# A change to a kernel

A Trainium2 kernel in Tile for eight cores. Each change is traced through the code before it is run; then its result is given, and at the end why.

## The inputs

From the reference program:

~~~python
kernel_name = 'mk_adj_ffn_d1_adj_r2_0c1cb7'
~~~

The reference program's inputs, by name, type and shape, before any split over the cores:

~~~text
x: bfloat16 [8192, 128]
adj: bfloat16 [8192, 8192]
L0_gnn_W: bfloat16 [128, 128]
L0_ffn_W_fx: bfloat16 [512, 128]
L0_ffn_b_fx: bfloat16 [512]
L0_ffn_W_x: bfloat16 [512, 128]
L0_ffn_b_x: bfloat16 [512]
L0_ffn_W_slice: bfloat16 [64, 64]
L0_ffn_b_slice: bfloat16 [64]
L0_ffn_temperature: bfloat16 [1, 8, 1, 1]
L0_ffn_hy_in_w: bfloat16 [1168, 512]
L0_ffn_hy_conv_w: bfloat16 [640, 3]
L0_ffn_hy_conv_b: bfloat16 [640]
L0_ffn_hy_dt_bias: bfloat16 [8]
L0_ffn_hy_A_log: bfloat16 [8]
L0_ffn_hy_D: bfloat16 [8]
L0_ffn_hy_fcD_w: bfloat16 [8, 512]
L0_ffn_hy_norm_w: bfloat16 [512]
L0_ffn_hy_out_w: bfloat16 [512, 512]
L0_ffn_out_w: bfloat16 [128, 512]
L0_ffn_out_b: bfloat16 [128]
~~~

## The kernel

This version passes the check below.

~~~python
import numpy as np
import concourse.bass as bass
import concourse.tile as tile
from concourse import mybir
B = mybir.dt.bfloat16
F = mybir.dt.float32
U = mybir.dt.uint32
ACT = mybir.ActivationFunctionType
ALU = mybir.AluOpType
AX = mybir.AxisListType
GROUPS = [list(range(8))]
def input_shard_spec():
    rows = ("core_a", "core_b", "hbm")
    return {"x": (rows, None), "adj": (rows, None)}
def _consts():
    p = np.arange(128)
    ident = np.eye(128)
    e4 = (p[:, None] % 32 == np.arange(32)[None, :])
    half = p // 64
    r = p % 64
    same = half[:, None] == half[None, :]
    fw = half == 0
    lm = same & np.where(fw[:, None], r[:, None] > r[None, :], r[:, None] < r[None, :])
    t = np.arange(64)
    rm = np.where(fw[:, None], r[:, None] <= t[None, :] - 1, r[:, None] >= t[None, :] + 1)
    id2 = r[:, None] == t[None, :]
    sel = np.zeros((128, 128))
    sel[0] = 1
    sel[32] = 1
    parts = [ident, e4, lm, rm, same, id2, sel]
    offs, o = [], 0
    for a in parts:
        offs.append((o, o + a.shape[1]))
        o += a.shape[1]
    return np.concatenate([a.astype(np.float32) for a in parts], axis=1), offs
def kernel(tc, ins, outs):
    nc = tc.nc
    w = {k[7:] if k.startswith("L0_ffn_") else k: v for k, v in ins.items()}
    x, adj, out = ins["x"], ins["adj"], outs[0]
    cnp, offs = _consts()
    NCON = cnp.shape[1]
    ctab = nc.inline_tensor(np.ascontiguousarray(cnp))
    KB = 1024
    with (
        tc.sbuf_pool(name="const", bufs=1) as cp,
        tc.sbuf_pool(name="keep", bufs=1) as kp,
        tc.sbuf_pool(name="big", bufs=1) as bigp,
        tc.sbuf_pool(name="stg", bufs=5) as stg,
        tc.psum_pool(name="psy", bufs=1) as psy,
        tc.psum_pool(name="psw", bufs=4) as psw,
        tc.psum_pool(name="psd", bufs=1) as psd,
    ):
        nc.scalar.preload_act_table_set("natural_log_exp_and_others")
        Sall = [kp.tile([128, 8, 128], B, name=f"Sall{t}") for t in range(8)]
        Urecv = kp.tile([128, 8, 264], B, name="Urecv")
        AT = [bigp.tile([128, 32, 128], U, name=f"AT{t}", offset=16 * KB * t) for t in range(8)]
        adjv = adj.rearrange("(q p t) (R s c) -> t q s p R c", q=4, p=32, t=8, R=8, s=4)
        stages = {}
        def issue(g):
            t, q = g // 4, g % 4
            st = stg.tile([128, 2048], B, name="st")
            stages[g] = st
            for s in range(4):
                pool = s == 3 or (s == 1 and q == 0)
                eng = nc.gpsimd if pool else nc.sync
                eng.dma_start(out=st[32 * s:32 * s + 32, :].rearrange("p (R c) -> p R c", R=8), in_=adjv[t, q, s])
        xo = kp.tile([128, 8, 128], B, name="xo")
        nc.scalar.dma_start(out=xo[:], in_=x.rearrange("(p t) d -> p t d", t=8))
        con = cp.tile([128, NCON], F, name="con")
        nc.scalar.dma_start(out=con[:], in_=ctab[:, :])
        for g in range(4):
            issue(g)
        conb = cp.tile([128, NCON], B, name="conb")
        def cf(i):
            return con[:, offs[i][0]:offs[i][1]]
        def cb(i):
            return conb[:, offs[i][0]:offs[i][1]]
        identb, e4f, lmf, rmf, rmb = cb(0), cf(1), cf(2), cf(3), cb(3)
        samef, id2f, selb = cf(4), cf(5), cb(6)
        onesb = cp.tile([128, 128], B, name="onesb")
        nc.vector.memset(onesb[:], 1.0)
        onesf = cp.tile([128, 1], F, name="onesf")
        nc.vector.memset(onesf[:], 1.0)
        o32 = cp.tile([128, 1], F, name="o32")
        nc.vector.memset(o32[:], 1.0 / 32)
        r512 = cp.tile([128, 1], B, name="r512")
        nc.vector.memset(r512[:], 1.0 / 512)
        epsb = cp.tile([128, 1], F, name="epsb")
        nc.vector.memset(epsb[:], 1e-5)
        cm = tc.collective(replica_groups=GROUPS, shared_outs=[s[:] for s in Sall] + [Urecv[:]], sems=9)
        cc = cm.__enter__()
        mv1 = kp.tile([128, 8, 2], F, name="mv1")
        for t in range(8):
            bs = cp.tile([128, 6], F, name="bs", bufs=2)
            nc.vector.bn_stats(bs[:], xo[:, t, :])
            nc.vector.bn_aggr(mv1[:, t, :], bs[:])
        nc.vector.tensor_copy(conb[:], con[:])
        negid = cp.tile([128, 128], B, name="negid")
        nc.vector.tensor_scalar(out=negid[:], in0=cf(0), scalar1=-1.0, scalar2=None, op0=ALU.mult)
        lr1 = kp.tile([128, 8], F, name="lr1")
        nc.scalar.activation(lr1[:], mv1[:, :, 1], ACT.Ln, bias=epsb[:])
        nc.vector.tensor_scalar(out=lr1[:], in0=lr1[:], scalar1=-0.5, scalar2=None, op0=ALU.mult)
        def load(name, shape, ap, eng=None):
            tl = cp.tile(shape, B, name=name)
            (eng or nc.gpsimd).dma_start(out=tl[:], in_=ap)
            return tl
        W = {}
        def row(ap, n):
            return ap.rearrange("(o c) -> o c", o=1)
        loads = [
            ("Wn", [128, 128], ins["L0_gnn_W"][:, :]),
            ("wx", [128, 4, 128], w["W_x"].rearrange("(k p) d -> p k d", p=128)),
            ("ws2", [64, 2, 64], w["W_slice"][:, :].unsqueeze(1).to_broadcast([64, 2, 64])),
            ("tmpb", [128, 8], w["temperature"].rearrange("a h b c -> (a b) (h c)").to_broadcast([128, 8])),
            ("bxc", [128, 4], w["b_x"].rearrange("(k p) -> p k", p=128)),
            ("bsl", [1, 2, 64], row(w["b_slice"], 64).unsqueeze(1).to_broadcast([1, 2, 64])),
            ("wfx", [128, 4, 128], w["W_fx"].rearrange("(k p) d -> p k d", p=128)),
            ("bfx", [128, 512], row(w["b_fx"], 512).to_broadcast([128, 512])),
            ("obr", [128, 128], row(w["out_b"], 128).to_broadcast([128, 128])),
            ("ow", [128, 512], w["out_w"][:, :]),
            ("fcn", [8, 512], w["hy_fcD_w"][:, :]),
            ("nwb", [128, 4], w["hy_norm_w"].rearrange("(k p) -> p k", p=128)),
            ("cwx", [128, 4, 3], w["hy_conv_w"][0:512, :].rearrange("(k p) t -> p k t", p=128)),
            ("cwy", [64, 2, 3], w["hy_conv_w"][512:640, :].rearrange("(k p) t -> p k t", p=64)),
            ("convb", [1, 640], row(w["hy_conv_b"], 640)),
            ("dtb", [1, 8], row(w["hy_dt_bias"], 8)),
            ("drow", [1, 8], row(w["hy_D"], 8)),
            ("alog", [128, 8], row(w["hy_A_log"], 8).to_broadcast([128, 8])),
        ]
        def emit_loads(n):
            for _ in range(n):
                if loads:
                    nm, shp, ap = loads.pop(0)
                    W[nm] = load(nm, shp, ap)
        WT = cp.tile([128, 128], B, name="WT")
        Wl = cp.tile([128, 8, 64], B, name="Wl")
        bcr = cp.tile([128, 512], B, name="bcr")
        WfxT = cp.tile([128, 4, 128], B, name="WfxT")
        owbd = cp.tile([128, 4, 2, 128], B, name="owbd")
        wsbd = cp.tile([128, 2, 64], B, name="wsbd")
        rtemp = cp.tile([128, 8], F, name="rtemp")
        fc8 = cp.tile([128, 4, 8], B, name="fc8")
        nwf = cp.tile([128, 4], F, name="nwf")
        cwf = cp.tile([128, 6, 3], F, name="cwf")
        drep = cp.tile([1, 8, 64], B, name="drep")
        Arow = cp.tile([128, 8], F, name="Arow")
        dia = cp.tile([128, 6, 3, 128], B, name="dia")
        def prep_f():
            for k in range(6):
                pn = 128 if k < 4 else 64
                nc.gpsimd.tensor_tensor(out=dia[0:pn, k, :, 0:pn], in0=identb[0:pn, 0:pn].unsqueeze(1).to_broadcast([pn, 3, pn]),
                                        in1=cwf[0:pn, k, :].unsqueeze(2).to_broadcast([pn, 3, pn]), op=ALU.mult)
        def prep_a():
            pw = psw.tile([128, 1024], B, name="pw", tag="w")
            nc.tensor.transpose(pw[:, 0:128], W["Wn"][:], identb)
            nc.tensor.transpose(pw[:, 128:192], W["ws2"][:].rearrange("p a b -> p (a b)"), identb[0:64, 0:64])
            nc.scalar.copy(WT[:], pw[:, 0:128])
            nc.gpsimd.memset(wsbd[:], 0.0)
            for a in range(2):
                nc.scalar.copy(wsbd[64 * a:64 * a + 64, a, :], pw[64 * a:64 * a + 64, 128:192])
            nc.vector.tensor_scalar(out=rtemp[:], in0=W["tmpb"][:], scalar1=1e-6, scalar2=None, op0=ALU.max)
            nc.vector.reciprocal(rtemp[:], rtemp[:])
        def prep_b():
            wsf = wsbd[:].rearrange("p a g -> p (a g)")
            pwl = psw.tile([128, 512], F, name="pwl", tag="w")
            for j in range(4):
                nc.tensor.matmul(pwl[:, 128 * j:128 * j + 128], W["wx"][:, j, :], wsf, start=True, stop=True, skip_group_check=True)
            nc.vector.tensor_tensor(out=Wl[:], in0=pwl[:].rearrange("p (h g) -> p h g", h=8), in1=rtemp[:].unsqueeze(2).to_broadcast([128, 8, 64]), op=ALU.mult)
        def prep_c():
            wsf = wsbd[:].rearrange("p a g -> p (a g)")
            pbc = psw.tile([128, 512], F, name="pbc", tag="w")
            for j in range(4):
                nc.tensor.matmul(pbc[0:1, 128 * j:128 * j + 128], W["bxc"][:, j:j + 1], wsf, start=True, stop=False, skip_group_check=True)
                nc.tensor.matmul(pbc[0:1, 128 * j:128 * j + 128], onesb[0:1, 0:1], W["bsl"][:].rearrange("p a g -> p (a g)"), start=False, stop=True, skip_group_check=True)
            bcf = cp.tile([1, 8, 64], F, name="bcf")
            nc.vector.tensor_tensor(out=bcf[:], in0=pbc[0:1, :].rearrange("p (h g) -> p h g", h=8), in1=rtemp[0:1, :].unsqueeze(2).to_broadcast([1, 8, 64]), op=ALU.mult)
            nc.gpsimd.memset(bcr[:], 0.0)
            bcf2 = bcf[:].rearrange("p h g -> p (h g)")
            nc.gpsimd.tensor_copy(bcr[0:1, :], bcf2)
            nc.gpsimd.tensor_tensor(out=bcr[32:33, :], in0=bcf2, in1=bcr[0:1, :], op=ALU.subtract)
        def prep_d():
            pw = psw.tile([128, 1024], B, name="pw", tag="w")
            for k in range(4):
                nc.tensor.transpose(pw[:, 128 * k:128 * k + 128], W["wfx"][:, k, :], identb)
            nc.scalar.copy(WfxT[:].rearrange("p k d -> p (k d)"), pw[:, 0:512])
        def prep_e():
            pw = psw.tile([128, 1024], B, name="pw", tag="w")
            for k in range(4):
                nc.tensor.transpose(pw[:, 128 * k:128 * k + 128], W["ow"][:, 128 * k:128 * k + 128], identb)
            for k in range(4):
                nc.tensor.transpose(pw[:, 512 + 8 * k:520 + 8 * k], W["fcn"][:, 128 * k:128 * k + 128], identb[0:8, 0:8])
            nc.gpsimd.memset(owbd[:], 0.0)
            for a in range(2):
                nc.scalar.copy(owbd[64 * a:64 * a + 64, :, a, :], pw[64 * a:64 * a + 64, 0:512].rearrange("p (k d) -> p k d", k=4))
            nc.scalar.copy(fc8[:].rearrange("p k h -> p (k h)"), pw[:, 512:544])
            nc.gpsimd.tensor_copy(nwf[:], W["nwb"][:])
            nc.gpsimd.tensor_copy(cwf[:, 0:4, :], W["cwx"][:])
            nc.gpsimd.tensor_copy(cwf[0:64, 4:6, :], W["cwy"][:])
            nc.gpsimd.tensor_copy(drep[:], W["drow"][:].unsqueeze(2).to_broadcast([1, 8, 64]))
            nc.vector.tensor_scalar(out=Arow[:], in0=W["alog"][:], scalar1=80.0, scalar2=None, op0=ALU.min)
            nc.scalar.activation(Arow[:], Arow[:], ACT.Exp)
        yps = [psy.tile([128, 512], F, name=f"yps{h}") for h in range(2)]
        dis = kp.tile([128, 8], F, name="dis")
        ldg = kp.tile([128, 8], F, name="ldg")
        def mm(i, tj, R):
            nc.tensor.matmul(yps[i // 4][:, 128 * (i % 4):128 * (i % 4) + 128], Sall[tj][:, R, :],
                             AT[i][:].bitcast(B).rearrange("p k (i r) -> p k i r", r=2)[:, 4 * R + tj // 2, :, tj % 2],
                             start=False, stop=False, skip_group_check=True)
        for t in range(8):
            degp = kp.tile([128, 2], F, name="degp", bufs=2)
            dps = psd.tile([128, 1], F, name="dps")
            for q in range(4):
                g = 4 * t + q
                if g + 4 < 32:
                    issue(g + 4)
                if t == 7 and q == 1:
                    for R in range(8):
                        for i in range(7):
                            mm(i, 6, R)
                st = stages.pop(g)
                if q < 2:
                    j1 = kp.tile([128, 2048], B, name="j1")
                    nc.scalar.activation(j1[:], st[:], ACT.Copy, accum_out=degp[:, q:q + 1])
                nc.vector.transpose(AT[t][:, :, 32 * q:32 * q + 32].rearrange("p (R b) i -> p R b i", b=4),
                                    st[:].bitcast(U).rearrange("p (R i b) -> p R b i", R=8, b=4))
                if q < 2:
                    nc.tensor.matmul(dps[32 * q:32 * q + 32, :], e4f, degp[:, q:q + 1], start=True, stop=True)
                else:
                    psr = psd.tile([128, 128], F, name="stp", tag="stp")
                    for m in range(4):
                        for c in range(4):
                            nc.tensor.matmul(psr[32 * c:32 * c + 32, :], onesb[:, 0:32], AT[t][:, 8 * c + 2 * m:8 * c + 2 * m + 2, 32 * q:32 * q + 32].bitcast(B),
                                             start=(m == 0), stop=(m == 3), skip_group_check=True)
                    rq = kp.tile([128, 32], F, name="rq", bufs=2)
                    nc.vector.tensor_reduce(out=rq[:], in_=psr[:].rearrange("p (k i r) -> p i k r", k=2, r=2), op=ALU.add, axis=AX.XY)
                    nc.tensor.matmul(dps[32 * q:32 * q + 32, :], rq[:], o32[:], start=True, stop=True)
            nc.scalar.activation(ldg[:, t:t + 1], dps[:], ACT.Ln, bias=onesf[:])
            rsd = kp.tile([128, 1], F, name="rsd", bufs=2)
            nc.scalar.activation(rsd[:], ldg[:, t:t + 1], ACT.Exp, scale=-0.5, bias=lr1[:, t:t + 1])
            S = kp.tile([128, 128], B, name="S", bufs=2)
            nc.vector.tensor_scalar(out=S[:], in0=xo[:, t, :], scalar1=mv1[:, t, 0:1], scalar2=rsd[:], op0=ALU.subtract, op1=ALU.mult)
            inc = cc.remote_dma_broadcast_einops(Sall[t][:], S[:], remote_sem=cc.sems[t], repeat="R p f -> S p R f")
            cc.wait_inc(cc.sems[t], inc, acquire=[Sall[t][:]])
            if t < 7:
                emit_loads(4)
            if t == 3:
                prep_a()
            elif t == 4:
                prep_b()
                prep_c()
            elif t == 5:
                prep_d()
            elif t == 6:
                prep_e()
            nc.tensor.matmul(yps[t // 4][:, 128 * (t % 4):128 * (t % 4) + 128], S[:], identb,
                             start=(t % 4 == 0), stop=False, skip_group_check=True)
            for tj in range(t):
                if tj == t - 1 and t < 7:
                    continue
                for R in range(8):
                    mm(t, tj, R)
            if 0 < t < 7:
                for R in range(8):
                    for i in range(t + 1):
                        mm(i, t - 1, R)
        nc.scalar.activation(dis[:], ldg[:], ACT.Exp, scale=-0.5)
        inst = []
        for k0, n in ((0, 4), (4, 4)):
            s_ = stg.tile([128, 4, 512], B, name="wst", tag="st")
            nc.gpsimd.dma_start(out=s_[:, 0:n, :], in_=w["hy_in_w"][128 * k0:128 * (k0 + n), :].rearrange("(k p) c -> p k c", p=128))
            inst.append(s_)
        s_ = stg.tile([128, 4, 512], B, name="wst", tag="st")
        nc.gpsimd.dma_start(out=s_[:, 0, :], in_=w["hy_in_w"][1024:1152, :])
        nc.gpsimd.dma_start(out=s_[0:16, 1, :], in_=w["hy_in_w"][1152:1168, :])
        inst.append(s_)
        hyo = stg.tile([128, 4, 512], B, name="wst", tag="st")
        nc.gpsimd.dma_start(out=hyo[:], in_=w["hy_out_w"].rearrange("(k p) c -> p k c", p=128))
        prep_f()
        off = [0]
        def bt(shape, dt, name):
            sz = {B: 2, F: 4}[dt]
            n = sz
            for s_ in shape[1:]:
                n *= s_
            o_ = off[0]
            off[0] += (n + 31) // 32 * 32
            return bigp.tile(shape, dt, name=name, offset=o_)
        def ring(n, shape, dt, name):
            tl = [bt(shape, dt, f"{name}{i}") for i in range(n)]
            return lambda i: tl[i % n]
        yTr = ring(3, [128, 128], B, "yT")
        rlr = ring(3, [128, 128], F, "rl")
        x1 = [bt([128, 128], F, f"x1_{t}") for t in range(8)]
        xn2 = [bt([128, 128], B, f"xn2_{t}") for t in range(8)]
        xTr = ring(8, [128, 128], B, "xT")
        if off[0] > 16 * KB:
            raise AssertionError(off[0])
        off[0] = 16 * KB
        exr = ring(3, [128, 8, 64], B, "ex")
        sw = [bt([128, 512], B, f"sw{t}") for t in range(8)]
        off[0] = 32 * KB
        inwT = [bt([128, 4, 1024 if a == 0 else 144], B, f"inwT{a}") for a in range(2)]
        off[0] = 48 * KB
        swT = bt([128, 4, 8, 128], B, "swT")
        st_sb = bt([128, 512], B, "st_sb")
        Us = bt([128, 264], B, "Us")
        off[0] = 64 * KB
        Fm = bt([128, 4, 2, 512], B, "Fm")
        off[0] = 80 * KB
        x1b = bt([128, 8, 128], F, "x1b")
        os_ = bt([128, 8, 128], B, "os_")
        stp = psd.tile([128, 512], F, name="stp", tag="stp")
        pu = psd.tile([128, 260], F, name="dps", tag="dps")
        mv2 = kp.tile([128, 8, 2], F, name="mv2")
        rs2 = kp.tile([128, 8], F, name="rs2")
        seq = [0, 4, 1, 5, 2, 6, 3, 7]
        def stage_a(n):
            t = seq[n]
            yT = yTr(n)
            nc.scalar.copy(yT[:], yps[t // 4][:, 128 * (t % 4):128 * (t % 4) + 128])
            po = psw.tile([128, 128], F, name="po", tag="w")
            nc.tensor.matmul(po[:], yT[:], WT[:], start=True, stop=True)
            rl = rlr(n)
            nc.scalar.activation(rl[:], po[:], ACT.Relu, scale=dis[:, t:t + 1])
            nc.gpsimd.tensor_tensor(out=x1[t][:], in0=rl[:], in1=xo[:, t, :], op=ALU.add)
        def stage_b(n):
            t = seq[n]
            bs = kp.tile([128, 6], F, name="bs2", bufs=3)
            nc.vector.bn_stats(bs[:], x1[t][:])
            nc.vector.bn_aggr(mv2[:, t, :], bs[:])
            nc.scalar.activation(rs2[:, t:t + 1], mv2[:, t, 1:2], ACT.Ln, bias=epsb[:])
            nc.scalar.activation(rs2[:, t:t + 1], rs2[:, t:t + 1], ACT.Exp, scale=-0.5)
            nc.vector.tensor_scalar(out=xn2[t][:], in0=x1[t][:], scalar1=mv2[:, t, 0:1], scalar2=rs2[:, t:t + 1], op0=ALU.subtract, op1=ALU.mult)
            pt = psw.tile([128, 128], B, name="pt", tag="w")
            nc.tensor.transpose(pt[:], xn2[t][:], identb)
            nc.scalar.copy(xTr(n)[:], pt[:])
        pls = {}
        def stage_c(n):
            t = seq[n]
            pl = psw.tile([128, 8, 64], F, name="pl", tag="w")
            pls[n] = pl
            plf = pl[:].rearrange("p h g -> p (h g)")
            nc.tensor.matmul(plf, xTr(n)[:], Wl[:].rearrange("p h g -> p (h g)"), start=True, stop=False)
            nc.tensor.matmul(plf, selb, bcr[:], start=False, stop=True)
            mx = kp.tile([128, 8], B, name="mx", bufs=3)
            nc.vector.tensor_reduce(out=mx[:], in_=pl[:], op=ALU.max, axis=AX.X)
            nc.tensor.matmul(pl[:], negid[:], mx[:].unsqueeze(2).to_broadcast([128, 8, 64]), start=False, stop=True, skip_group_check=True)
            ex = exr(n)
            nc.scalar.activation(ex[:], pl[:], ACT.Exp)
        def stage_d(n):
            t = seq[n]
            ex = exr(n)
            sm = kp.tile([128, 8], F, name="sm", bufs=3)
            nc.vector.tensor_reduce(out=sm[:], in_=ex[:], op=ALU.add, axis=AX.X)
            nc.vector.reciprocal(sm[:], sm[:])
            nc.gpsimd.tensor_tensor(out=sw[t][:].rearrange("p (h g) -> p h g", h=8), in0=ex[:], in1=sm[:].unsqueeze(2).to_broadcast([128, 8, 64]), op=ALU.mult)
        def stage_e(n):
            t = seq[n]
            nc.tensor.matmul(stp[:], xn2[t][:], sw[t][:], start=(n == 0), stop=(n == 7))
            for h in range(8):
                pa = 64 * (h % 2)
                nc.tensor.matmul(pu[pa:pa + 64, 64 * (h // 2):64 * (h // 2) + 64], W["bfx"][:, 64 * h:64 * h + 64], sw[t][:, 64 * h:64 * h + 64],
                                 start=(n == 0 and h < 2), stop=False, skip_group_check=True)
            for j in range(4):
                nc.tensor.matmul(pu[:, 256 + j:257 + j], sw[t][:, 128 * j:128 * j + 128], onesb[:, 0:1], start=False, stop=False, skip_group_check=True)
        def prep_inw(kt):
            pw = psw.tile([128, 1024], B, name="pw", tag="w")
            if kt < 4:
                for k in range(8):
                    nc.tensor.transpose(pw[:, 128 * k:128 * k + 128], inst[k // 4][:, k % 4, 128 * kt:128 * kt + 128], identb)
                nc.scalar.copy(inwT[0][:, kt, :], pw[:])
            else:
                for k in range(4):
                    nc.tensor.transpose(pw[:, 144 * k:144 * k + 128], inst[2][:, 0, 128 * k:128 * k + 128], identb)
                    nc.tensor.transpose(pw[:, 144 * k + 128:144 * k + 144], inst[2][0:16, 1, 128 * k:128 * k + 128], identb[0:16, 0:16])
                nc.scalar.copy(inwT[1][:].rearrange("p k c -> p (k c)"), pw[:, 0:576])
        for n in range(8):
            t = seq[n]
            for R in range(8):
                mm(t, 7, R)
            if n > 0:
                stage_a(n - 1)
            if n > 2:
                stage_b(n - 3)
        stage_a(7)
        pb, pc, pd_, pe_ = 5, 0, 0, 0
        for n in range(8):
            stage_c(n)
            if n + 5 < 8:
                stage_b(n + 5)
            if n > 0:
                stage_d(n - 1)
            if n > 1:
                stage_e(n - 2)
            if 2 <= n < 7:
                prep_inw(n - 2)
        stage_d(7)
        stage_e(6)
        stage_e(7)
        nc.vector.tensor_copy(st_sb[:, 0:256], stp[:, 0:256])
        nc.scalar.copy(st_sb[:, 256:512], stp[:, 256:512])
        for h in range(8):
            pa = 64 * (h % 2)
            nc.tensor.matmul(pu[pa:pa + 64, 64 * (h // 2):64 * (h // 2) + 64], WfxT[:].rearrange("p k d -> p (k d)")[:, 64 * h:64 * h + 64], st_sb[:, 64 * h:64 * h + 64], start=False, stop=True, skip_group_check=True)
        nc.vector.tensor_copy(Us[:, 0:260], pu[:])
        nc.vector.tensor_tensor(out=Us[:, 260:264], in0=pu[:, 256:260], in1=Us[:, 256:260], op=ALU.subtract)
        inc = cc.remote_dma_broadcast_einops(Urecv[:], Us[:], remote_sem=cc.sems[8], repeat="R p f -> S p R f")
        cc.wait_inc(cc.sems[8], inc, acquire=[Urecv[:]])
        cm.__exit__(None, None, None)
        for kt in range(4):
            for jh in range(2):
                pf = psw.tile([128, 2, 2, 128], F, name="pf", tag="w")
                for j in range(2):
                    nc.tensor.matmul(pf[:, j, :, :], hyo[:, 2 * jh + j, 128 * kt:128 * kt + 128], owbd[:, 2 * jh + j, :, :], start=True, stop=True, skip_group_check=True)
                nc.scalar.activation(Fm[:, kt, :, 256 * jh:256 * jh + 256].rearrange("p a (j d) -> p j a d", j=2), pf[:], ACT.Copy, scale=nwf[:, kt:kt + 1])
        for j in range(4):
            pt = psw.tile([128, 1024], B, name="pt2", tag="w")
            for t in range(8):
                nc.tensor.transpose(pt[:, 128 * t:128 * t + 128], sw[t][:, 128 * j:128 * j + 128], identb)
            nc.vector.tensor_copy(swT[:, j, :, :].rearrange("p t i -> p (t i)"), pt[:])
        for t in range(8):
            nc.gpsimd.tensor_tensor(out=x1b[:, t, :], in0=x1[t][:], in1=W["obr"][:], op=ALU.add)
        class wk:
            @staticmethod
            def tile(shape, dt, name, bufs=1):
                return bt(shape, dt, name)
        off[0] = 86 * KB
        if True:
            pus = psw.tile([128, 4, 64], F, name="pus", tag="w")
            pusf = pus[:].rearrange("p j g -> p (j g)")
            for R in range(8):
                nc.tensor.matmul(pusf, identb, Urecv[:, R, 0:256], start=(R == 0), stop=(R == 7))
            sn = wk.tile([128, 4], F, name="sn")
            nc.vector.tensor_reduce(out=sn[:], in_=Urecv[:, :, 256:264].rearrange("p r (l j) -> p j r l", l=2), op=ALU.add, axis=AX.XY)
            nc.vector.tensor_scalar(out=sn[:], in0=sn[:], scalar1=1e-5, scalar2=None, op0=ALU.add)
            nc.vector.reciprocal(sn[:], sn[:])
            dg = wk.tile([128, 4, 64], F, name="dg")
            nc.vector.tensor_tensor(out=dg[:], in0=id2f.unsqueeze(1).to_broadcast([128, 4, 64]), in1=sn[:].unsqueeze(2).to_broadcast([128, 4, 64]), op=ALU.mult)
            prp = psw.tile([128, 4, 64], F, name="prp", tag="w")
            nc.tensor.matmul(prp[:].rearrange("p j g -> p (j g)"), samef, dg[:].rearrange("p j g -> p (j g)"), start=True, stop=True)
            rep = wk.tile([128, 4, 64], F, name="rep")
            nc.scalar.copy(rep[:], prp[:])
            uT = wk.tile([128, 4, 64], B, name="uT")
            nc.vector.tensor_tensor(out=uT[:], in0=pus[:], in1=rep[:], op=ALU.mult)
            dtb, convb = W["dtb"], W["convb"]
            pdt = psd.tile([128, 8], F, name="dps", tag="dps")
            for d in range(2):
                o_ = pdt[64 * d:64 * d + 64, :]
                for kt in range(4):
                    nc.tensor.matmul(o_, uT[:, kt, :], inwT[1][:, kt, 128 + 8 * d:136 + 8 * d], start=(kt == 0), stop=False, skip_group_check=True)
                nc.tensor.matmul(o_, onesb[0:1, 0:64], dtb[:], start=False, stop=True, skip_group_check=True)
            px0 = psw.tile([128, 6, 64], F, name="px0", tag="w")
            for k in range(6):
                for kt in range(4):
                    if k < 4:
                        lh, n = inwT[0][:, kt, 512 + 128 * k:640 + 128 * k], 128
                    else:
                        lh, n = inwT[1][:, kt, 64 * (k - 4):64 * (k - 4) + 64], 64
                    nc.tensor.matmul(px0[0:n, k, :], lh, uT[:, kt, :], start=(kt == 0), stop=(kt == 3), skip_group_check=True)
            xb = wk.tile([128, 6, 66], B, name="xb", bufs=1)
            nc.gpsimd.memset(xb[:], 0.0)
            nc.scalar.copy(xb[0:64, 4:6, 2:66], px0[0:64, 4:6, :])
            nc.vector.tensor_copy(xb[:, 0:4, 2:66], px0[:, 0:4, :])
            pz = psw.tile([128, 4, 64], F, name="pz", tag="w")
            for k in range(4):
                for kt in range(4):
                    nc.tensor.matmul(pz[:, k, :], inwT[0][:, kt, 128 * k:128 * k + 128], uT[:, kt, :], start=(kt == 0), stop=(kt == 3), skip_group_check=True)
            pxb = psw.tile([128, 6, 64], F, name="pxb", tag="w")
            for k in (4, 5, 0, 1, 2, 3):
                lo, n = (128 * k, 128) if k < 4 else (512 + 64 * (k - 4), 64)
                for tap in range(3):
                    nc.tensor.matmul(pxb[0:n, k, :], dia[0:n, k, tap, 0:n], xb[0:n, k, tap:tap + 64], start=(tap == 0), stop=False, skip_group_check=True)
                nc.tensor.matmul(pxb[0:n, k, :], convb[:, lo:lo + n], onesb[0:1, 0:64], start=False, stop=True, skip_group_check=True)
            def sig(dst, src):
                nc.scalar.activation(dst, src, ACT.Exp, scale=-1.0)
                nc.scalar.activation(dst, dst, ACT.Ln, bias=onesf[0:dst.shape[0], :])
                nc.scalar.activation(dst, dst, ACT.Exp, scale=-1.0)
            nab = wk.tile([128, 8], F, name="nab")
            dtm = wk.tile([128, 8], F, name="dtm")
            nc.vector.tensor_scalar(out=dtm[:], in0=pdt[:], scalar1=0.0, scalar2=None, op0=ALU.max)
            nc.vector.scalar_tensor_tensor(out=nab[:], in0=dtm[:], scalar=-2.0, in1=pdt[:], op0=ALU.mult, op1=ALU.add)
            nc.scalar.activation(nab[:], nab[:], ACT.Exp)
            nc.scalar.activation(nab[:], nab[:], ACT.Ln, bias=onesf[:])
            dt = wk.tile([128, 8], F, name="dt")
            nc.vector.tensor_tensor(out=dt[:], in0=nab[:], in1=dtm[:], op=ALU.add)
            ar = wk.tile([128, 8], F, name="ar")
            nc.vector.tensor_tensor(out=ar[:], in0=dt[:], in1=Arow[:], op=ALU.mult)
            nc.vector.tensor_scalar(out=ar[:], in0=ar[:], scalar1=110.0, scalar2=None, op0=ALU.min)
            ra = wk.tile([128, 8, 64], F, name="ra")
            nc.vector.tensor_tensor(out=ra[:], in0=rmf.unsqueeze(1).to_broadcast([128, 8, 64]), in1=ar[:].unsqueeze(2).to_broadcast([128, 8, 64]), op=ALU.mult)
            pe = psw.tile([128, 8, 64], F, name="pe", tag="w")
            nc.tensor.matmul(pe[:].rearrange("p h t -> p (h t)"), lmf, ra[:].rearrange("p h t -> p (h t)"), start=True, stop=True)
            dec = wk.tile([128, 8, 64], B, name="dec")
            nc.scalar.activation(dec[:], pe[:], ACT.Exp, scale=-1.0)
            xs = wk.tile([128, 4, 2, 64], B, name="xs")
            bc = wk.tile([64, 2, 68], B, name="bcT")
            nc.vector.memset(bc[:], 0.0)
            e = wk.tile([128, 6, 64], F, name="sie")
            sig(e[0:64, 4:6, :], pxb[0:64, 4:6, :])
            sig(e[:, 0:4, :], pxb[:, 0:4, :])
            nc.vector.tensor_tensor(out=bc[:, :, 2:66], in0=pxb[0:64, 4:6, :], in1=e[0:64, 4:6, :], op=ALU.mult)
            nc.vector.tensor_tensor(out=xs[:, :, 0, :], in0=pxb[:, 0:4, :], in1=e[:, 0:4, :], op=ALU.mult)
            nc.vector.tensor_copy(xs[:, :, 1, :], xs[:, :, 0, :])
            pg = psd.tile([128, 64], F, name="stp", tag="stp")
            nc.tensor.matmul(pg[0:64, :], bc[:, 0, 2:66], bc[:, 1, 1:65], start=True, stop=True, skip_group_check=True)
            nc.tensor.matmul(pg[64:128, :], bc[:, 0, 2:66], bc[:, 1, 3:67], start=True, stop=True, skip_group_check=True)
            gm = wk.tile([128, 64], B, name="gm")
            nc.vector.tensor_tensor(out=gm[:], in0=pg[:], in1=rmf, op=ALU.mult)
            MT = wk.tile([128, 8, 64], B, name="MT")
            nc.vector.tensor_tensor(out=MT[:], in0=dec[:], in1=gm[:].unsqueeze(1).to_broadcast([128, 8, 64]), op=ALU.mult)
            pxn = psw.tile([128, 512], B, name="pxn", tag="w")
            for k in range(4):
                nc.tensor.transpose(pxn[:, 128 * k:128 * k + 128], xs[:, k, :, :].rearrange("p a t -> p (a t)"), identb)
            xdt = wk.tile([128, 8, 64], B, name="xdt")
            nc.vector.tensor_tensor(out=xdt[:], in0=pxn[:].rearrange("p (h c) -> p h c", h=8), in1=dt[:].unsqueeze(2).to_broadcast([128, 8, 64]), op=ALU.mult)
            pfc = psw.tile([128, 4, 64], F, name="pfc", tag="w")
            for k in range(4):
                for kt in range(4):
                    for a in range(2):
                        nc.tensor.matmul(pfc[64 * a:64 * a + 64, k, :], fc8[:, kt, 2 * k + a:2 * k + a + 1].to_broadcast([128, 64]), xs[:, kt, 0, :], start=(kt == 0), stop=False, skip_group_check=True)
                nc.tensor.matmul(pfc[:, k, :], drep[:, 2 * k:2 * k + 2, :].rearrange("p a c -> p (a c)"), onesb[0:1, 0:64], start=False, stop=True, skip_group_check=True)
            zs = wk.tile([128, 4, 64], F, name="zs")
            sig(zs[:], pz[:])
            nc.vector.tensor_tensor(out=zs[:], in0=pz[:], in1=zs[:], op=ALU.mult)
            py = psy.tile([128, 4, 64], F, name="yps0", tag="yps0")
            for h in range(8):
                pa = 64 * (h % 2)
                nc.tensor.matmul(py[pa:pa + 64, h // 2, :], xdt[:, h, :], MT[:, h, :], start=True, stop=True, skip_group_check=True)
            ys = wk.tile([128, 4, 64], F, name="ys")
            nc.vector.tensor_tensor(out=ys[:], in0=pfc[:], in1=xs[:, :, 0, :], op=ALU.mult)
            nc.vector.tensor_tensor(out=ys[:], in0=py[:], in1=ys[:], op=ALU.add)
            yg = wk.tile([128, 4, 64], B, name="yg")
            nc.vector.tensor_tensor(out=yg[:], in0=ys[:], in1=zs[:], op=ALU.mult)
            sq = wk.tile([128, 4, 2, 64], B, name="sq")
            for d in range(2):
                nc.scalar.activation(sq[:, :, d, :], yg[:], ACT.Square)
            prs = psd.tile([128, 8], F, name="dps", tag="dps")
            for kt in range(4):
                nc.tensor.matmul(prs[:, 0:1], sq[:, kt, :, :].rearrange("p a t -> p (a t)"), r512[:], start=(kt == 0), stop=(kt == 3))
            rs3 = wk.tile([128, 1], F, name="rs3")
            nc.scalar.activation(rs3[:], prs[:, 0:1], ACT.Ln, bias=epsb[:])
            nc.scalar.activation(rs3[:], rs3[:], ACT.Exp, scale=-0.5)
            pm = psw.tile([128, 512], F, name="pm", tag="w")
            for kt in range(4):
                for par in range(2):
                    nc.tensor.matmul(pm[64 * par:64 * par + 64, :], yg[:, kt, :], Fm[:, kt, par, :], start=(kt == 0), stop=(kt == 3), skip_group_check=True)
            Ms = wk.tile([128, 4, 128], B, name="Ms")
            nc.vector.tensor_scalar(out=Ms[:].rearrange("p j d -> p (j d)"), in0=pm[:], scalar1=rs3[:], scalar2=None, op0=ALU.mult)
            for hf in range(2):
                pq = psw.tile([128, 4, 128], F, name="pq", tag="w")
                for t4 in range(4):
                    for j in range(4):
                        nc.tensor.matmul(pq[:, t4, :], swT[:, j, 4 * hf + t4, :], Ms[:, j, :], start=(j == 0), stop=(j == 3), skip_group_check=True)
                nc.vector.tensor_tensor(out=os_[:, 4 * hf:4 * hf + 4, :], in0=pq[:], in1=x1b[:, 4 * hf:4 * hf + 4, :], op=ALU.add)
            orecv = bigp.tile([128, 8, 1024], B, name="orecv", offset=112 * KB)
            _gather(tc, nc, os_, orecv, out)
def _gather(tc, nc, Os, orecv, out):
    with tc.collective(replica_groups=GROUPS, shared_outs=[orecv[:]], sems=1) as c2:
        inc = c2.remote_dma_broadcast_einops(orecv[:], Os[:].rearrange("p t d -> p (t d)"), remote_sem=c2.sems[0], repeat="R p f -> S p R f")
        c2.wait_inc(c2.sems[0], inc, acquire=[orecv[:]])
    ov = out.rearrange("(R p t) d -> R p (t d)", R=8, t=8)
    for R in range(8):
        [nc.sync, nc.scalar][R % 2].dma_start(out=ov[R], in_=orecv[:, R, :])
~~~

## The check

Each version is built for the chip and then run in the instruction-level simulator with its race detector on. The run must end, and the outputs must be finite and agree with the reference within bounds. A version can fail by a data race, a semaphore race, a deadlock, NaN or inf, wrong values, a read of memory that it has not written, or a refusal by the build. The simulator fills memory that was never written with NaN and refuses most reads of bytes that still belong to an earlier tile. Tile gives a tile its slot at its first write; tiles of one tag take their slots in the order in which the code first writes them, while other ready work may be reordered; a deadlock over slots is found when the kernel is built. The race detector takes semaphore waits and drains, with what follows from them, as order. Queue order serves between TensorE's matmuls and transposes, except in the row-tile case below; on another engine it does not order a compute instruction's write after an earlier compute instruction's read, whatever the distance. It also counts as data races, when nothing orders them, two engines on one PSUM bank and 32-partition quadrant, reads included; two matmuls from different row tiles of one tiling mode into one bank and quadrant; and two Pool instructions in which different Q7 cores both read or both write the same 16 partitions, the cores being counted from each operand's start partition. A wait on an engine's compute instruction covers its earlier compute instructions. Most reads of SBUF or PSUM bytes last written under another tensor's name are refused, padding included.

## Change 1, to the kernel above

~~~diff
--- before.py
+++ after.py
@@ -45,7 +45,7 @@
         tc.sbuf_pool(name="const", bufs=1) as cp,
         tc.sbuf_pool(name="keep", bufs=1) as kp,
         tc.sbuf_pool(name="big", bufs=1) as bigp,
-        tc.sbuf_pool(name="stg", bufs=5) as stg,
+        tc.sbuf_pool(name="stg", bufs=3) as stg,
         tc.psum_pool(name="psy", bufs=1) as psy,
         tc.psum_pool(name="psw", bufs=4) as psw,
         tc.psum_pool(name="psd", bufs=1) as psd,
@@ -54,22 +54,35 @@
         Sall = [kp.tile([128, 8, 128], B, name=f"Sall{t}") for t in range(8)]
         Urecv = kp.tile([128, 8, 264], B, name="Urecv")
         AT = [bigp.tile([128, 32, 128], U, name=f"AT{t}", offset=16 * KB * t) for t in range(8)]
+        adjp = adj.rearrange("(q p u t) (R s c) -> u q s p (t R) c", q=4, p=32, u=4, t=2, R=8, s=4)
         adjv = adj.rearrange("(q p t) (R s c) -> t q s p R c", q=4, p=32, t=8, R=8, s=4)
-        stages = {}
-        def issue(g):
-            t, q = g // 4, g % 4
-            st = stg.tile([128, 2048], B, name="st")
-            stages[g] = st
-            for s in range(4):
-                pool = s == 3 or (s == 1 and q == 0)
-                eng = nc.gpsimd if pool else nc.sync
-                eng.dma_start(out=st[32 * s:32 * s + 32, :].rearrange("p (R c) -> p R c", R=8), in_=adjv[t, q, s])
+        units = []
+        for tp in range(2):
+            units += [[(2 * tp, q), (2 * tp + 1, q)] for q in range(4)]
+        for t in range(4, 8):
+            units += [[(t, 0), (t, 1)], [(t, 2), (t, 3)]]
+        tiles = {}
+        def issue(u):
+            if u >= len(units):
+                return
+            st = stg.tile([128, 2, 2048], B, name="st")
+            tiles[u] = st
+            (t, q), (t2, q2) = units[u]
+            if t2 != t:
+                for s in range(4):
+                    nc.sync.dma_start(out=st[32 * s:32 * s + 32, :, :].rearrange("p t (R c) -> p (t R) c", R=8),
+                                      in_=adjp[t // 2, q, s])
+            else:
+                for hf, (t, q) in enumerate(units[u]):
+                    for s in range(4):
+                        eng = nc.gpsimd if s == 3 else nc.sync
+                        eng.dma_start(out=st[32 * s:32 * s + 32, hf, :].rearrange("p (R c) -> p R c", R=8), in_=adjv[t, q, s])
         xo = kp.tile([128, 8, 128], B, name="xo")
         nc.scalar.dma_start(out=xo[:], in_=x.rearrange("(p t) d -> p t d", t=8))
         con = cp.tile([128, NCON], F, name="con")
         nc.scalar.dma_start(out=con[:], in_=ctab[:, :])
-        for g in range(4):
-            issue(g)
+        issue(0)
+        issue(1)
         conb = cp.tile([128, NCON], B, name="conb")
         def cf(i):
             return con[:, offs[i][0]:offs[i][1]]
@@ -144,7 +157,6 @@
         cwf = cp.tile([128, 6, 3], F, name="cwf")
         drep = cp.tile([1, 8, 64], B, name="drep")
         Arow = cp.tile([128, 8], F, name="Arow")
-        dia = cp.tile([128, 6, 3, 128], B, name="dia")
         def prep_f():
             for k in range(6):
                 pn = 128 if k < 4 else 64
@@ -206,34 +218,35 @@
             nc.tensor.matmul(yps[i // 4][:, 128 * (i % 4):128 * (i % 4) + 128], Sall[tj][:, R, :],
                              AT[i][:].bitcast(B).rearrange("p k (i r) -> p k i r", r=2)[:, 4 * R + tj // 2, :, tj % 2],
                              start=False, stop=False, skip_group_check=True)
-        for t in range(8):
-            degp = kp.tile([128, 2], F, name="degp", bufs=2)
+        pend = []
+        fin = {}
+        def emit_mm(n):
+            for _ in range(min(n, len(pend))):
+                mm(*pend.pop(0))
+        def rowsum(t, q, st):
+            if q < 2:
+                j1 = kp.tile([128, 2048], B, name="j1")
+                nc.scalar.activation(j1[:], st, ACT.Copy, accum_out=fin[t][:, q:q + 1])
+                return
+            key = ("r", t // 2 if t < 4 else t)
+            if key not in fin:
+                fin[key] = psd.tile([128, 4, 128], F, name="stp", tag="stp")
+            psr = fin[key][:, 2 * (t % 2):2 * (t % 2) + 2, :]
+            for m in range(4):
+                for c in range(4):
+                    nc.tensor.matmul(psr[32 * c:32 * c + 32, q - 2, :], onesb[:, 0:32], AT[t][:, 8 * c + 2 * m:8 * c + 2 * m + 2, 32 * q:32 * q + 32].bitcast(B),
+                                     start=(m == 0), stop=(m == 3), skip_group_check=True)
+        def finish(t):
+            rq = kp.tile([128, 2, 32], F, name="rq", bufs=2)
+            psr = fin["r", t // 2 if t < 4 else t][:, 2 * (t % 2):2 * (t % 2) + 2, :]
+            nc.vector.tensor_reduce(out=rq[:], in_=psr.rearrange("p a (k i r) -> p a i k r", k=2, r=2), op=ALU.add, axis=AX.XY)
             dps = psd.tile([128, 1], F, name="dps")
+            degp = fin.pop(t)
             for q in range(4):
-                g = 4 * t + q
-                if g + 4 < 32:
-                    issue(g + 4)
-                if t == 7 and q == 1:
-                    for R in range(8):
-                        for i in range(7):
-                            mm(i, 6, R)
-                st = stages.pop(g)
-                if q < 2:
-                    j1 = kp.tile([128, 2048], B, name="j1")
-                    nc.scalar.activation(j1[:], st[:], ACT.Copy, accum_out=degp[:, q:q + 1])
-                nc.vector.transpose(AT[t][:, :, 32 * q:32 * q + 32].rearrange("p (R b) i -> p R b i", b=4),
-                                    st[:].bitcast(U).rearrange("p (R i b) -> p R b i", R=8, b=4))
                 if q < 2:
                     nc.tensor.matmul(dps[32 * q:32 * q + 32, :], e4f, degp[:, q:q + 1], start=True, stop=True)
                 else:
-                    psr = psd.tile([128, 128], F, name="stp", tag="stp")
-                    for m in range(4):
-                        for c in range(4):
-                            nc.tensor.matmul(psr[32 * c:32 * c + 32, :], onesb[:, 0:32], AT[t][:, 8 * c + 2 * m:8 * c + 2 * m + 2, 32 * q:32 * q + 32].bitcast(B),
-                                             start=(m == 0), stop=(m == 3), skip_group_check=True)
-                    rq = kp.tile([128, 32], F, name="rq", bufs=2)
-                    nc.vector.tensor_reduce(out=rq[:], in_=psr[:].rearrange("p (k i r) -> p i k r", k=2, r=2), op=ALU.add, axis=AX.XY)
-                    nc.tensor.matmul(dps[32 * q:32 * q + 32, :], rq[:], o32[:], start=True, stop=True)
+                    nc.tensor.matmul(dps[32 * q:32 * q + 32, :], rq[:, q - 2, :], o32[:], start=True, stop=True)
             nc.scalar.activation(ldg[:, t:t + 1], dps[:], ACT.Ln, bias=onesf[:])
             rsd = kp.tile([128, 1], F, name="rsd", bufs=2)
             nc.scalar.activation(rsd[:], ldg[:, t:t + 1], ACT.Exp, scale=-0.5, bias=lr1[:, t:t + 1])
@@ -241,41 +254,51 @@
             nc.vector.tensor_scalar(out=S[:], in0=xo[:, t, :], scalar1=mv1[:, t, 0:1], scalar2=rsd[:], op0=ALU.subtract, op1=ALU.mult)
             inc = cc.remote_dma_broadcast_einops(Sall[t][:], S[:], remote_sem=cc.sems[t], repeat="R p f -> S p R f")
             cc.wait_inc(cc.sems[t], inc, acquire=[Sall[t][:]])
-            if t < 7:
-                emit_loads(4)
-            if t == 3:
-                prep_a()
-            elif t == 4:
-                prep_b()
-                prep_c()
-            elif t == 5:
-                prep_d()
-            elif t == 6:
-                prep_e()
             nc.tensor.matmul(yps[t // 4][:, 128 * (t % 4):128 * (t % 4) + 128], S[:], identb,
                              start=(t % 4 == 0), stop=False, skip_group_check=True)
             for tj in range(t):
-                if tj == t - 1 and t < 7:
-                    continue
-                for R in range(8):
-                    mm(t, tj, R)
-            if 0 < t < 7:
-                for R in range(8):
-                    for i in range(t + 1):
-                        mm(i, t - 1, R)
+                pend.extend((t, tj, R) for R in range(8))
+            if t < 7:
+                pend.extend((i, t, R) for R in range(8) for i in range(t + 1))
+        preps = {(4, 0): [prep_a], (4, 3): [prep_b], (5, 0): [prep_c], (5, 2): [prep_d], (6, 0): [prep_e]}
+        ET = mybir.EngineType
+        done = []
+        with tc.manual_schedule(engines={ET.PE, ET.Activation, ET.DVE, ET.Pool, ET.SP}):
+            slot = 0
+            for u, un in enumerate(units):
+                issue(u + 2)
+                for hf, (t, q) in enumerate(un):
+                    st = tiles[u][:, hf, :]
+                    if t not in fin:
+                        fin[t] = kp.tile([128, 2], F, name="degp", bufs=3)
+                    nc.vector.transpose(AT[t][:, :, 32 * q:32 * q + 32].rearrange("p (R b) i -> p R b i", b=4),
+                                        st.bitcast(U).rearrange("p (R i b) -> p R b i", R=8, b=4))
+                    for tt in done:
+                        finish(tt)
+                    done = []
+                    for f in preps.get((t, q), []):
+                        f()
+                    if t < 4:
+                        emit_mm(-(-len(pend) // max(1, 8 - (slot % 8))))
+                    else:
+                        emit_mm(-(-len(pend) // (4 - q)))
+                    rowsum(t, q, st)
+                    if u < 6 and slot > 0:
+                        emit_loads(2)
+                    if q == 3:
+                        done.append(t)
+                    slot += 1
+            for tt in done:
+                finish(tt)
+            emit_mm(len(pend))
         nc.scalar.activation(dis[:], ldg[:], ACT.Exp, scale=-0.5)
-        inst = []
-        for k0, n in ((0, 4), (4, 4)):
-            s_ = stg.tile([128, 4, 512], B, name="wst", tag="st")
-            nc.gpsimd.dma_start(out=s_[:, 0:n, :], in_=w["hy_in_w"][128 * k0:128 * (k0 + n), :].rearrange("(k p) c -> p k c", p=128))
-            inst.append(s_)
-        s_ = stg.tile([128, 4, 512], B, name="wst", tag="st")
-        nc.gpsimd.dma_start(out=s_[:, 0, :], in_=w["hy_in_w"][1024:1152, :])
-        nc.gpsimd.dma_start(out=s_[0:16, 1, :], in_=w["hy_in_w"][1152:1168, :])
-        inst.append(s_)
-        hyo = stg.tile([128, 4, 512], B, name="wst", tag="st")
-        nc.gpsimd.dma_start(out=hyo[:], in_=w["hy_out_w"].rearrange("(k p) c -> p k c", p=128))
-        prep_f()
+        wa = stg.tile([128, 8, 512], B, name="wst", tag="st")
+        nc.gpsimd.dma_start(out=wa[:], in_=w["hy_in_w"][0:1024, :].rearrange("(k p) c -> p k c", p=128))
+        wb = stg.tile([128, 8, 512], B, name="wst", tag="st")
+        nc.gpsimd.dma_start(out=wb[:, 0, :], in_=w["hy_in_w"][1024:1152, :])
+        nc.gpsimd.dma_start(out=wb[0:16, 1, :], in_=w["hy_in_w"][1152:1168, :])
+        nc.gpsimd.dma_start(out=wb[:, 4:8, :], in_=w["hy_out_w"].rearrange("(k p) c -> p k c", p=128))
+        hyo = wb[:, 4:8, :]
         off = [0]
         def bt(shape, dt, name):
             sz = {B: 2, F: 4}[dt]
@@ -306,6 +329,7 @@
         Us = bt([128, 264], B, "Us")
         off[0] = 64 * KB
         Fm = bt([128, 4, 2, 512], B, "Fm")
+        dia = bt([128, 6, 3, 128], B, "dia")
         off[0] = 80 * KB
         x1b = bt([128, 8, 128], F, "x1b")
         os_ = bt([128, 8, 128], B, "os_")
@@ -367,12 +391,12 @@
             pw = psw.tile([128, 1024], B, name="pw", tag="w")
             if kt < 4:
                 for k in range(8):
-                    nc.tensor.transpose(pw[:, 128 * k:128 * k + 128], inst[k // 4][:, k % 4, 128 * kt:128 * kt + 128], identb)
+                    nc.tensor.transpose(pw[:, 128 * k:128 * k + 128], wa[:, k, 128 * kt:128 * kt + 128], identb)
                 nc.scalar.copy(inwT[0][:, kt, :], pw[:])
             else:
                 for k in range(4):
-                    nc.tensor.transpose(pw[:, 144 * k:144 * k + 128], inst[2][:, 0, 128 * k:128 * k + 128], identb)
-                    nc.tensor.transpose(pw[:, 144 * k + 128:144 * k + 144], inst[2][0:16, 1, 128 * k:128 * k + 128], identb[0:16, 0:16])
+                    nc.tensor.transpose(pw[:, 144 * k:144 * k + 128], wb[:, 0, 128 * k:128 * k + 128], identb)
+                    nc.tensor.transpose(pw[:, 144 * k + 128:144 * k + 144], wb[0:16, 1, 128 * k:128 * k + 128], identb[0:16, 0:16])
                 nc.scalar.copy(inwT[1][:].rearrange("p k c -> p (k c)"), pw[:, 0:576])
         for n in range(8):
             t = seq[n]
@@ -407,6 +431,7 @@
         inc = cc.remote_dma_broadcast_einops(Urecv[:], Us[:], remote_sem=cc.sems[8], repeat="R p f -> S p R f")
         cc.wait_inc(cc.sems[8], inc, acquire=[Urecv[:]])
         cm.__exit__(None, None, None)
+        prep_f()
         for kt in range(4):
             for jh in range(2):
                 pf = psw.tile([128, 2, 2, 128], F, name="pf", tag="w")
~~~

### Trace

1. Hunks in order.
 - Pool `stg` goes from 5 to 3 buffers; `st` goes from [128,2048] to [128,2,2048] bf16. New view `adjp`, list `units`, and a new `issue(u)`. The first issues are `issue(0)`, `issue(1)`.
 - `dia` leaves `cp` and becomes a `bt` tile after `Fm`.
 - The degree loop is split into `rowsum`, `finish` and a `pend` list; `stp` becomes [128,4,128], `rq` [128,2,32], and `degp` has 3 buffers.
 - `tc.manual_schedule` covers PE, ACT, DVE, Pool and SP; `emit_loads` and the preps move.
 - `inst` and `hyo` become `wa` and `wb`; `prep_f()` moves behind `cm.__exit__`.

2. SBUF space. `stg`: 5×4096 = 20480 becomes 3×8192 = 24576, +4096. `dia`: 6·3·128·2 = 4608 leaves `cp`. `rq`: 2×128 becomes 2×256, +256. `degp`: one more small buffer, +32 at most. Net about −224 bytes. `big` still ends at 128 KiB. No growth.

3. DMA view. A row of adj is 8·4·256 = 8192 elements. In `adjp`, `t` steps one row (8192) and `R` steps 1024 with count 8, so `(t R)` is one step of 1024, count 16. Row index = q·256 + p·8 + u·2 + t, while `adjv` has q·256 + p·8 + t; with u = `t // 2` and the two tiles 2u and 2u+1 the rows agree. The destination `"p t (R c) -> p (t R) c"` steps 256, count 16, since 8·256 = 2048. Shapes are [32,16,256] on both sides, with 512-byte runs. `units` pairs (2tp,q) with (2tp+1,q), so half 0 is the even tile, as `tiles[u][:, hf, :]` expects. All 128 partitions come from s = 0..3. Legal, and the data are right.

4. Slots of `st`. Units: 8 paired plus 8 single-tile, 16 in all, 32 slots. At u=0, `issue(2)` takes the third buffer. At u=1, `issue(3)` needs the buffer of unit 0, whose readers (transpose and `rowsum` of slots 0 and 1) are earlier in the code. At u=13, `issue(15)` needs unit 12's buffer; u=14 and u=15 return at once. Is there a cycle under a fixed order? Each release depends only on earlier instructions in every engine's order, so none. `wa` and `wb` follow on the same tag, and their buffers come from units 13 and 14.

5. `degp`. `fin[t]` is made at the first slot of t, first written by `accum_out=fin[t][:, q:q+1]` at q=0. Tiles 0 and 1 are open together; tile 2 opens at slot 8, where `finish(1)` runs before `rowsum(2,0)`. Tile 3 reuses tile 0's buffer, last read in `finish(0)` at slot 7. `finish` reads columns 0 and 1, both written. Closed.

6. Order of `finish`. Slot 6 is (0,3): `done=[0]`. Slot 7 is (1,3): transpose, `finish(0)`, `rowsum(1,3)`, `done=[1]`. Slot 8 is (2,0): `finish(1)`. Later `finish(4)` is at (5,0), and `finish(7)` is after the loop. So finishes run 0..7 in order, each after all four transposes of its AT tile and all four rowsums.

7. The shared `stp` bank. [128,4,128] fp32 is 2048 bytes, one bank. Tiles 0 and 1 share key ("r",0): columns 0–255 and 256–511. Does a later `start=(m == 0)` destroy another sum? Within quadrant c, the four m matmuls of one (t,q) finish before the next (t,q) opens in PE order; the Trainium skill's PSUM page says first_mm clears bits and not data over the bank and written quadrants. A completed group needs no bits, so its data stand.
 `finish(0)` reads columns 0–255 on DVE, then `rowsum(1,3)` writes columns 384–511 of the same bank on PE. Is it a bank collision? It is one tile, and Tile orders two engines on one bank within a tensor, so the matmul waits for the reduce; rowsum(1,2) is also an earlier same-bank write that the reduce waits for. Closed.
 Tile ("r",1) is first written at rowsum(2,2), after `finish(1)`. For t=5 only slices 2:4 are written, and only 2:4 are read. No unwritten PSUM is read.

8. The reduce operand: `"p a (k i r) -> p a i k r"` has free dims 2,32,2,2 with steps 128,2,64,1. The skill's SBUF page describes an operand as a start address and a 4-D tensor layout, with partitions separate, so four free dims fit. XY folds k and r, leaving [128,2,32] = `rq`. The single PSUM input is legal on DVE. `rq[:, q - 2, :]` is [128,32], as the dps matmul wants.

9. Coverage of mm. `finish(t)` appends (t,tj,R) for tj<t, and for t<7 (i,t,R) for i≤t. Pair (i,tj) with i>tj appears once at `finish(i)`; with i≤tj≤6 once at `finish(tj)`. tj=7 stays in the later loop `mm(t, 7, R)`. All 64 pairs occur once. Each mm comes after the S matmul of its column block, and the only clears are `start=(t % 4 == 0)` at t=0 and t=4; no mm touches `yps[1]` before `finish(4)`. After the loop `emit_mm(len(pend))` empties the list. Sums are right.

10. Cross-core wait. At slot 7, `emit_mm` issues all 8 (0,0,R), and PE waits for `Sall[0]` from every core. Can one core's send depend on another's later step? The send of tile t hangs on `finish(t)`, whose PE and DVE work follows only mms of tj<t. The dependency descends to t=0, which needs no receive. `cc.sems[t]` is used once per t as before. The inner working of `manual_schedule` is not printed; in code order nothing forms a cycle.

11. Loads and preps. `emit_loads(2)` runs for u<6 and slot>0: slots 1..11, 11 calls, 22 ≥ 18, so the list is empty by slot 9. `prep_a` at slot 16 finds Wn, ws2 and tmpb; `prep_e` at (6,0) finds fcn, cwx and cwy. All five preps are listed, `prep_b` after `prep_a` and `prep_c` after it. In `prep_c` the Pool subtract into `bcr[32:33]` reads `bcr[0:1]`, so its wait on the copy also covers the memset. PSUM tag "w" has four buffers, all consumed in order.

12. `wa` and `wb`. wa [128,8,512] holds rows k·128+p; `wa[:, k, ...]` equals the former `inst[k // 4][:, k % 4]`. wb writes `[:,0]`, `[0:16,1]` and `[:,4:8]`; the reads are exactly `[:,0]`, `[0:16,1]` and `hyo[:, 2 * jh + j]`, that is 4..7. Gap 2..3 and partitions 16+ of index 1 are never read.

13. `dia`. `Fm` ends at 64 KiB + 8192 = 72 KiB; `dia` occupies 72 to 76.5 KiB, below `x1b` at 80. These bytes belonged to AT4, whose last reads are `mm(4, 7, R)`, well before `prep_f()`. Does anyone touch `dia` earlier? No: its only reader is the conv loop, `dia[0:n, k, tap, 0:n]`, the very ranges that prep_f writes, and the conv follows. `prep_f` reads `cwf`, filled in `prep_e`, within [0:pn,k]. The closure name is bound before the call. Pool operands all start at partition 0, as do the following `x1b` operands, so the cores match.

14. Smaller tags. `dps`, `rsd`, `S` and `j1` are reused with all readers earlier in code. `dis` reads all eight `ldg` columns after the last finish. The later `stp` [128,512] follows `finish(7)`, and `pu` follows its dps.

15. Weighing. No step ended in a fault. The riskiest new access is the shared `stp` bank, with DVE reducing one tile's half while PE still has the other tile's group to write; it closes with `finish(tt)` standing before `rowsum(t, q, st)` in one tensor, where Tile orders the bank. What remains is the unprinted behaviour of `manual_schedule` and the 4-dim reduce operand. The forecast is a pass.

Verdict before the run: it passes the check (chance of passing: 80 in 100).

### Result

The version passed the check.

## Why change 1 passed

A near version deadlocked:

~~~text
concourse.bass_interp.DeadlockException: Deadlock detected!
Tile stp_275 (needed by I-276, InstMatmult from kernel.py::235) is waiting for a slot of tag 'stp' (without tag= or offset=, a tile's tag is its name) of pool 'psd' (bufs=1); all of that tag's slots are held by stp_253.
Tile st_408 (needed by I-409, InstDMACopy from kernel.py::73) is waiting for a slot of tag 'st' (without tag= or offset=, a tile's tag is its name) of pool 'stg' (bufs=3); all of that tag's slots are held by st_247, st_296, st_366.
If the tiles on a line above must be live at the same time, raise bufs= for their tag or give some of them another tag.
[cut]
~~~

From that version to this one:

~~~diff
--- before.py
+++ after.py
@@ -229,6 +229,8 @@
                 nc.scalar.activation(j1[:], st, ACT.Copy, accum_out=fin[t][:, q:q + 1])
                 return
-            psr = psd.tile([128, 2, 128], F, name="stp", tag="stp") if q == 2 else fin[t, 2]
-            fin[t, 2] = psr
+            key = ("r", t // 2 if t < 4 else t)
+            if key not in fin:
+                fin[key] = psd.tile([128, 4, 128], F, name="stp", tag="stp")
+            psr = fin[key][:, 2 * (t % 2):2 * (t % 2) + 2, :]
             for m in range(4):
                 for c in range(4):
@@ -237,6 +239,6 @@
         def finish(t):
             rq = kp.tile([128, 2, 32], F, name="rq", bufs=2)
-            psr = fin.pop((t, 2))
-            nc.vector.tensor_reduce(out=rq[:], in_=psr[:].rearrange("p a (k i r) -> p a i k r", k=2, r=2), op=ALU.add, axis=AX.XY)
+            psr = fin["r", t // 2 if t < 4 else t][:, 2 * (t % 2):2 * (t % 2) + 2, :]
+            nc.vector.tensor_reduce(out=rq[:], in_=psr.rearrange("p a (k i r) -> p a i k r", k=2, r=2), op=ALU.add, axis=AX.XY)
             dps = psd.tile([128, 1], F, name="dps")
             degp = fin.pop(t)
~~~

The change interleaves tiles 0 and 1 (and 2 and 3) through `units += [[(2 * tp, q), (2 * tp + 1, q)] for q in range(4)]`. Their row sums are therefore open together: (0,2), (1,2), (0,3), (1,3). Tag `stp` of `psd` has one slot.

In the near version each t made its own `stp` at q == 2. The tile for t=1 is first written at (1,2), while t=0's tile still has its q=3 matmuls and the reduce in `finish(0)` to come. Those stand later in the code, and `tc.manual_schedule` holds PE to that order, so the slot can never be freed. The message says this: `stp_275`, needed by an `InstMatmult`, waits for a slot held by `stp_253`. That these are tiles 1 and 0 is likely; the message gives no t. The `st` line is likely a consequence: the three held staging tiles have readers behind the stuck matmul.

Here the line `key = ("r", t // 2 if t < 4 else t)` gives both tiles of a pair one [128,4,128] fp32 tile, 2048 bytes, one bank, with columns split by `2 * (t % 2)`. The next key is first written at (2,2), after `finish(1)`, which is emitted in slot (2,0). The deciding rule, one slot per live tile of a tag, comes from the message.

On a chip. No chip run of this version is shown, and a pass in the simulator leaves that open.

The trace in hindsight. Step 7 decided it: it put tiles 0 and 1 under one key, in one bank, and the next `stp` after `finish(1)`. It closed the bank and accumulation sides and the reuse order, though it did not state that separate tiles would deadlock.

Step 13 holds too: `Fm` and `dia` start at 64 and 72 KiB and AT4 spans 64 to 80 KiB, and the words "as do the following `x1b` operands, so the cores match" speak of start partitions, from which the cores are counted.

Step 10 left `manual_schedule` unprinted; the pass settles that it builds and runs here.

To carry over. When a change interleaves work that used to run tile by tile, count how many tiles of each one-slot tag are open at once, from first write to last read in code order, and check that they share one tile or have enough slots.
